# Pacing the TensorE one-hot steps of the edge loop against the progress of the GpSimd row gathers

A Trainium2 kernel in raw Bass, reviewed for correctness before it was run.

## The reference

~~~python
import numpy as np
import jax
import jax.numpy as jnp
def _softmax(x, axis=-1):
    return jax.nn.softmax(x, axis=axis)
def _gelu(x):
    return jax.nn.gelu(x, approximate=True)
def _silu(x):
    return jax.nn.silu(x)
def _sigmoid(x):
    return jax.nn.sigmoid(x)
def _layernorm(x, axis=-1, eps=1e-05):
    m = jnp.mean(x, axis=axis, keepdims=True)
    v = jnp.var(x, axis=axis, keepdims=True)
    return (x - m) / jnp.sqrt(v + eps)
def _scatter_add(tgt, idx, src, axis=0):
    return tgt.at[idx].add(src)
def _segment_sum(src, seg, n):
    return jax.ops.segment_sum(src, seg, n)
kernel_name = 'mk_gnn_preln_d2_gnn_r8_315edd'
def setup_inputs(seed: int=0):
    np.random.seed(seed)
    _w = jnp.asarray
    def _rec_inputs():
        import jax
        import jax.numpy as jnp
        _gk = jax.random.key(seed)
        x = 0.0001712 + 1 * jax.random.normal(jax.random.fold_in(_gk, 1), (12500, 16), jnp.float32)
        _s = jax.random.randint(jax.random.fold_in(_gk, 2), (200000,), 0, 12500, jnp.int32)
        _d = jax.random.randint(jax.random.fold_in(_gk, 3), (200000,), 0, 12500, jnp.int32)
        _loop = jnp.arange(12500, dtype=jnp.int32)
        src = jnp.concatenate([_s, _d, _loop])
        dst = jnp.concatenate([_d, _s, _loop])
        _o = jnp.argsort(dst, stable=True)
        src = src[_o]
        dst = dst[_o]
        edge_attr_8 = 0.000714719 + 1.00021 * jax.random.normal(jax.random.fold_in(_gk, 12), (412500, 8), jnp.float32)
        edge_weight1 = jax.random.uniform(jax.random.fold_in(_gk, 14), (412500, 1), jnp.float32, 0.0, 1)
        return (x, src, dst, edge_attr_8, edge_weight1)
    x, src, dst, edge_attr_8, edge_weight1 = _rec_inputs()
    def _L0_gnn_setup():
        import jax, jax.numpy as jnp
        import numpy as np
        N_NODES = 6250
        N_EDGES = 50000
        D = 16
        E_FEAT = 8
        N_LAYERS = 3
        BN_EPS = 1e-05
        def _nnconv(x, src, dst, edge_attr, ew, eb, rw, rb):
            W = (edge_attr @ ew + eb).reshape(edge_attr.shape[0], x.shape[1], rw.shape[1])
            xj = x[src]
            msg = jnp.einsum('ei,eio->eo', xj, W)
            agg = jax.ops.segment_sum(msg, dst, num_segments=x.shape[0])
            return agg + x @ rw + rb
        def _batchnorm(x, gamma, beta):
            mean = jnp.mean(x, axis=0)
            var = jnp.mean(jnp.square(x - mean), axis=0)
            return (x - mean) * jax.lax.rsqrt(var + BN_EPS) * gamma + beta
        key = jax.random.key(seed)
        ks = jax.random.split(key, 12)
        x = jax.random.normal(ks[0], (N_NODES, D), dtype=jnp.float32)
        edge_index = jax.random.randint(ks[1], (2, N_EDGES), 0, N_NODES, dtype=jnp.int64)
        edge_attr = jax.random.normal(ks[2], (N_EDGES, E_FEAT), dtype=jnp.float32)
        s = 0.1
        edge_w = jax.random.normal(ks[3], (N_LAYERS, E_FEAT, D * D), dtype=jnp.float32) * s
        edge_b = jax.random.normal(ks[4], (N_LAYERS, D * D), dtype=jnp.float32) * s
        root_w = jax.random.normal(ks[5], (N_LAYERS, D, D), dtype=jnp.float32) * s
        root_b = jax.random.normal(ks[6], (N_LAYERS, D), dtype=jnp.float32) * s
        bn_gamma = jnp.ones((N_LAYERS - 1, D), dtype=jnp.float32)
        bn_beta = jnp.zeros((N_LAYERS - 1, D), dtype=jnp.float32)
        pred_w = jax.random.normal(ks[7], (D, D), dtype=jnp.float32) * s
        pred_b = jax.random.normal(ks[8], (D,), dtype=jnp.float32) * s
        return {'x': x, 'edge_index': edge_index, 'edge_attr': edge_attr, 'edge_w': edge_w, 'edge_b': edge_b, 'root_w': root_w, 'root_b': root_b, 'bn_gamma': bn_gamma, 'bn_beta': bn_beta, 'pred_w': pred_w, 'pred_b': pred_b}
    _L0_gnn_all = _L0_gnn_setup()
    _L0_gnn_in = {k: v for k, v in _L0_gnn_all.items() if k in ('edge_w', 'edge_b', 'root_w', 'root_b', 'bn_gamma', 'bn_beta', 'pred_w', 'pred_b')}
    del _L0_gnn_all
    def _L1_gnn_setup():
        import jax, jax.numpy as jnp
        import numpy as np
        N_NODES = 25000
        N_RAND_EDGES = 800000
        D = 16
        key = jax.random.key(seed)
        k1, k2, k3, k4, k5, k6 = jax.random.split(key, 6)
        inputs = jax.random.normal(k1, (N_NODES, D), dtype=jnp.float32)
        src_r = jax.random.randint(k2, (N_RAND_EDGES,), 0, N_NODES, dtype=jnp.int32)
        dst_r = jax.random.randint(k3, (N_RAND_EDGES,), 0, N_NODES, dtype=jnp.int32)
        loop = jnp.arange(N_NODES, dtype=jnp.int32)
        src = jnp.concatenate([src_r, loop])
        dst = jnp.concatenate([dst_r, loop])
        E = src.shape[0]
        timestamp = jax.random.uniform(k4, (E, 1), dtype=jnp.float32)
        W = jax.random.normal(k5, (D, D), dtype=jnp.float32) * (1.0 / np.sqrt(D))
        b = jax.random.normal(k6, (D,), dtype=jnp.float32) * 0.01
        return {'inputs': inputs, 'timestamp': timestamp, 'W': W, 'b': b, 'src': src, 'dst': dst}
    _L1_gnn_all = _L1_gnn_setup()
    _L1_gnn_in = {k: v for k, v in _L1_gnn_all.items() if k in ('W', 'b')}
    del _L1_gnn_all
    return {'x': x, 'src': src, 'dst': dst, 'edge_attr_8': edge_attr_8, 'edge_weight1': edge_weight1, 'L0_gnn_edge_w': _L0_gnn_in['edge_w'], 'L0_gnn_edge_b': _L0_gnn_in['edge_b'], 'L0_gnn_root_w': _L0_gnn_in['root_w'], 'L0_gnn_root_b': _L0_gnn_in['root_b'], 'L0_gnn_bn_gamma': _L0_gnn_in['bn_gamma'], 'L0_gnn_bn_beta': _L0_gnn_in['bn_beta'], 'L0_gnn_pred_w': _L0_gnn_in['pred_w'], 'L0_gnn_pred_b': _L0_gnn_in['pred_b'], 'L1_gnn_W': _L1_gnn_in['W'], 'L1_gnn_b': _L1_gnn_in['b']}
def reference(x, src, dst, edge_attr_8, edge_weight1, L0_gnn_edge_w, L0_gnn_edge_b, L0_gnn_root_w, L0_gnn_root_b, L0_gnn_bn_gamma, L0_gnn_bn_beta, L0_gnn_pred_w, L0_gnn_pred_b, L1_gnn_W, L1_gnn_b):
    import jax
    import jax.numpy as jnp
    def _L0_gnn_ref(x, edge_index, edge_attr, edge_w, edge_b, root_w, root_b, bn_gamma, bn_beta, pred_w, pred_b):
        import jax, jax.numpy as jnp
        import numpy as np
        N_NODES = 6250
        N_EDGES = 50000
        D = 16
        E_FEAT = 8
        N_LAYERS = 3
        BN_EPS = 1e-05
        def _nnconv(x, src, dst, edge_attr, ew, eb, rw, rb):
            W = (edge_attr @ ew + eb).reshape(edge_attr.shape[0], x.shape[1], rw.shape[1])
            xj = x[src]
            msg = jnp.einsum('ei,eio->eo', xj, W)
            agg = jax.ops.segment_sum(msg, dst, num_segments=x.shape[0])
            return agg + x @ rw + rb
        def _batchnorm(x, gamma, beta):
            mean = jnp.mean(x, axis=0)
            var = jnp.mean(jnp.square(x - mean), axis=0)
            return (x - mean) * jax.lax.rsqrt(var + BN_EPS) * gamma + beta
        src, dst = (edge_index[0], edge_index[1])
        h = x
        for i in range(N_LAYERS - 1):
            h = _nnconv(h, src, dst, edge_attr, edge_w[i], edge_b[i], root_w[i], root_b[i])
            h = _batchnorm(h, bn_gamma[i], bn_beta[i])
            h = jax.nn.relu(h)
        h = _nnconv(h, src, dst, edge_attr, edge_w[-1], edge_b[-1], root_w[-1], root_b[-1])
        h = jax.nn.relu(h)
        return h @ pred_w + pred_b
    def _L1_gnn_ref(inputs, timestamp, W, b, src, dst):
        import jax, jax.numpy as jnp
        import numpy as np
        N_NODES = 25000
        N_RAND_EDGES = 800000
        D = 16
        msg = inputs[src] * timestamp
        h = jax.ops.segment_max(msg, dst, num_segments=inputs.shape[0])
        return h @ W.T + b
    edge_index = jnp.stack([src, dst])
    h = jnp.maximum(_layernorm(x, axis=-1), 0.0)
    x = x + _L0_gnn_ref(h, edge_index, edge_attr_8, L0_gnn_edge_w, L0_gnn_edge_b, L0_gnn_root_w, L0_gnn_root_b, L0_gnn_bn_gamma, L0_gnn_bn_beta, L0_gnn_pred_w, L0_gnn_pred_b)
    h = jnp.maximum(_layernorm(x, axis=-1), 0.0)
    x = x + _L1_gnn_ref(h, edge_weight1, L1_gnn_W, L1_gnn_b, src, dst)
    return x
_drawn_inputs = setup_inputs
def setup_inputs(seed=0):
    import zlib
    import numpy as np
    out = dict(_drawn_inputs(seed))
    spreads = {'L0_gnn_bn_gamma': (1.0, 0.2), 'L0_gnn_bn_beta': (0.0, 0.1)}
    factors = {'L0_gnn_root_b': 7.875, 'L1_gnn_b': 8.0}
    for name, (base, spread) in spreads.items():
        noise = np.random.default_rng([zlib.crc32(name.encode()), seed]).standard_normal(out[name].shape)
        drawn = base * np.exp(spread * noise) if base else spread * noise
        out[name] = jnp.asarray(drawn.astype(out[name].dtype))
    for name, factor in factors.items():
        out[name] = (out[name] * factor).astype(out[name].dtype)
    return out
~~~

## The kernel before

This version passed the check below.

Parts that the change does not touch are left out, as marked.

~~~python
import numpy as np
import concourse.bass as bass
from concourse import mybir
from contextlib import ExitStack
F32, BF16, F16, I32 = mybir.dt.float32, mybir.dt.bfloat16, mybir.dt.float16, mybir.dt.int32
F32R = mybir.dt.float32r
ALU = mybir.AluOpType
ACT = mybir.ActivationFunctionType
AX = mybir.AxisListType
P = 128
N, D, EF, E, LAYERS = 12500, 16, 8, 412500, 3
FB = EF + 1
ROW = FB * D
NB = -(-N // P)
NPAD = NB * P
LAST = N - (NB - 1) * P
T = 26
CHUNKS = 124
STREAM = T * CHUNKS
EPAD = P * STREAM
SLOTS = 2
GB = 7
GROUPS = NB // GB
CW = ROW + D
PER_BANK = 512 // CW
TP = 8
TH = 5
HALVES = ((0, TH), (TH, TP))
TG = T - TP
ZONES = 4
NEAR = 25
BANKS = 4
HEAD = 4
W0, W1, W2 = 104, 64, 62
PE_EDGES = TP * P
FAR = 2.0 ** 90
BIG = 1.5e38
LN_EPS = BN_EPS = 1e-5
# ... lines 39 to 44 left out
def build(nc, io):
    ctx = ExitStack()
    def sb(name, shape, dt=F32):
        return ctx.enter_context(nc.sbuf_tensor(name, shape, dt))
    def sem(name):
        return Count(ctx.enter_context(nc.semaphore(name)))
    def slots(make, name, *a):
        return [make(f"{name}{s}", *a) for s in range(SLOTS)]
    with ctx:
        conv_table = nc.dram_tensor("conv_table", (NPAD, ROW), F32, kind="Internal").ap()
        max_table = nc.dram_tensor("max_table", (NPAD, D), F32, kind="Internal").ap()
        scanned = nc.dram_tensor("scanned", (EPAD, D), F32, kind="Internal").ap()
        key_rows = nc.dram_tensor("key_rows", (CHUNKS, PE_EDGES), F16, kind="Internal").ap()
        near_rows = nc.dram_tensor("near_rows", (CHUNKS, PE_EDGES), F16, kind="Internal").ap()
# ... lines 59 to 98 left out
        G = slots(sb, "gathered", [P, T, ROW])
# ... lines 100 to 118 left out
        pT = [ctx.enter_context(nc.psum_tensor(f"pT{s}", [P, 512], F32)) for s in range(SLOTS)]
        pY = [ctx.enter_context(nc.psum_tensor(f"pY{s}", [P, 3, 512], F32)) for s in range(SLOTS)]
# ... lines 121 to 151 left out
        s_out = sem("s_out")
        tick = {e: sem(f"s_tick_{e}") for e in ("pool", "act", "dve", "pe", "sp")}
        programs = {e: [] for e in ("sync", "gpsimd", "scalar", "vector", "tensor")}
        def on(engine):
# ... lines 156 to 175 left out
        IN_ALL = s_in.n
        FIRST_ALL = bump(s_first, 16 * len(first_loads))
# ... lines 178 to 183 left out
        INIT_ALL = 2 + 2 * SLOTS
        zone_f = nears[0][0:CHUNKS, :]
        def vector_start(e):
            e.memset(ones[:, :], 1.0).then_inc(s_init.sem, 1)
            for s in range(SLOTS):
                e.memset(hs[s][:, :], 1.0).then_inc(s_init.sem, 1)
                e.memset(run[s][:, :, :], 0.0).then_inc(s_init.sem, 1)
                e.sem_inc(s_free[s].sem, 1)
                if TP < 2 * TH:
                    e.memset(xe[s][:, TP * D:], 0.0)
                e.memset(parts[s][:, NB:ZONES * NEAR, :].bitcast(F32), 0.0)
            e.memset(carry[:, D:D + 1], 1.0).then_inc(s_init.sem, 1)
# ... lines 196 to 249 left out
        credits("sp", "sync", s_runfree + s_rowsfree)
        credits("pe", "tensor", s_tr + s_mm + [s_prod])
        credits("dve", "vector", [s_pick] * BANKS)
        s_pick.n = BANKS
# ... lines 254 to 260 left out
        def norm_relu():
# ... lines 262 to 265 left out
            def vec(e):
# ... lines 267 to 275 left out
                step(e, tt(e, tmp[:, :, :], h[:, :, :], spread(stat2[:, :]), ALU.mult))
                step(e, e.tensor_scalar(h[:, :, :], tmp[:, :, :], 0.0, None, ALU.max))
            on("vector")(vec)
            def act(e):
# ... lines 280 to 286 left out
        def node_product(weights, width, out_fn, store, wait_weights=None):
# ... lines 288 to 314 left out
            def pe_turn(e, i, s):
                gate(e, "pe", s_hs[s], i + (b["hs"][s] + 1))
                e.transpose(pT[s][0:GB * D + 1, 0:P], hs[s][:, :], ident[:, :]).then_inc(s_tr[s].sem, 1)
            def pe_pair(e, i, more):
                for s in range(SLOTS):
                    gate(e, "pe", s_hT[s], i + (b["hT"][s] + 1))
                    if more:
                        pe_turn(e, i + 1, s)
                    gate(e, "pe", s_rows[s], i + b["rows"][s])
                    for n, (k, m) in enumerate(pieces):
                        ins = e.matmul(pY[s][:, n, 0:m * width], hT[s][:, :],
                                       weights[:, k * width:(k + m) * width], start=True, stop=True)
                    ins.then_inc(s_mm[s].sem, 1)
            def pe(e):
                if wait_weights is not None:
                    e.wait_ge(wait_weights[0].sem, wait_weights[1])
                for s in range(SLOTS):
                    pe_turn(e, 0, s)
                with e.Fori(0, it - 1) as i:
                    pe_pair(e, i, True)
                pe_pair(e, it - 1, False)
            on("tensor")(pe)
            def vec(e):
                with e.Fori(0, GROUPS // SLOTS) as i:
                    for s in range(SLOTS):
                        gate(e, "dve", s_mm[s], i + b["mm"][s] + 1)
                        if store:
                            gate(e, "dve", s_rowsfree[s], i + b["rf"][s])
                        for n, (k, m) in enumerate(pieces):
                            ps = pY[s][:, n, 0:m * width].rearrange("p (b c) -> p b c", c=width)
                            ins = out_fn(e, s, ps, i * SLOTS + s, k, m)
                        ins.then_inc(s_rows[s].sem, 1)
            on("vector")(vec)
            if store:
                def sp(e):
                    with e.Fori(0, it) as i:
                        for s in range(SLOTS):
                            gate(e, "sp", s_rows[s], i + b["rows"][s] + 1)
                            e.dma_start(conv_rows[:, bass.ds((i * SLOTS + s) * GB, GB), :],
                                        rows[s][:, :, :]).then_inc(store_sems[s].sem, 16)
                        for s in range(SLOTS):
                            gate(e, "sp", store_sems[s], i * 16 + 16)
                            e.sem_inc(s_rowsfree[s].sem, 1)
                    e.sem_inc(s_tab.sem, 1)
                on("sync")(sp)
                bump(s_tab)
            for cs in (s_hs, s_tr, s_hT, s_mm, s_rows) + ((s_rowsfree,) if store else ()):
                for c in cs:
                    bump(c, it)
        def pool_gather(name, table, width, steps, iters, ready):
            got = slots(sem, f"s_got_{name}")
            b_idx = [c.n for c in s_idx]
            def pool(e):
                for c, v in ready:
                    e.wait_ge(c.sem, v)
                with e.Fori(0, iters) as i:
                    for s in range(SLOTS):
                        gate(e, "pool", s_idx[s], i + (b_idx[s] + 1))
                        for t in range(steps):
                            e.indirect_dma_start(
                                out=G[s][:, t, 0:width], out_offset=None, in_=table[:, :],
                                in_offset=bass.IndirectOffsetOnAxis(ap=idx[s][:, t:t + 1], axis=0)
                            ).then_inc(got[s].sem, 16)
            on("gpsimd")(pool)
            for c in s_free + s_idx:
                bump(c, iters)
            return got
        def node_gather(name, indices, indices_ready, table, width, ready, vec_group):
            b_free = [c.n for c in s_free]
            iters = GROUPS // SLOTS
            def act(e):
                e.wait_ge(s_v.sem, indices_ready)
                with e.Fori(0, iters) as i:
                    for s in range(SLOTS):
                        gate(e, "act", s_free[s], i + b_free[s])
                        e.copy(idx[s][:, 0:GB], indices[:, bass.ds((i * SLOTS + s) * GB, GB)]
                               ).then_inc(s_idx[s].sem, 1)
            on("scalar")(act)
            got = pool_gather(name, table, width, GB, iters, ready)
            def vec(e):
                with e.Fori(0, iters) as i:
                    for s in range(SLOTS):
                        gate(e, "dve", got[s], (i + 1) * (16 * GB))
                        vec_group(e, i, s)
            on("vector")(vec)
        def load_keys(e, keyed, n, s):
            for tile, ap, k in ((keys[s], key_rows, P), (nears[s], near_rows, P)):
                e.dma_start(tile[0:k, :], ap[bass.ds(n, 1), :].to_broadcast([k, PE_EDGES])
                            ).then_inc(keyed[s].sem, 16)
        def hot_zones(e, n, s, zones, b_abs):
            at = n * (2 * ZONES) + (b_abs + zones[0] * 2)
            for k, z in enumerate(zones):
                gate(e, "act", s_abs, at + (k - 1))
                e.activation(apart[k][:, :], keys[s][:, :], ACT.Abs, bias=zone_lane[:, z:z + 1]
                             ).then_inc(s_abs.sem, 1)
            for k, z in enumerate(zones):
                gate(e, "act", s_abs, at + (k + 1))
                e.activation(hot_key[s][:, z, :], apart[k][:, :], ACT.Relu, bias=1.0, scale=-1.0
                             ).then_inc(s_abs.sem, 1)
        def hots_begin(e, keyed, i, s, b_abs):
            gate(e, "act", keyed[s], i * 32 + 32)
            hot_zones(e, i * SLOTS + s, s, (0, 1), b_abs)
        def hots_end(e, i, s, b_abs):
            hot_zones(e, i * SLOTS + s, s, (2, 3), b_abs)
            e.activation(not_near[s][:, :], nears[s][:, :], ACT.Abs,
                         bias=zone_lane[:, ZONES:ZONES + 1], scale=FAR).then_inc(s_hotk[s].sem, 1)
        def first_keys(name):
            keyed = slots(sem, f"s_keyed_{name}")
            b_hotk = [c.n for c in s_hotk]
            def sp(e):
                for s in range(SLOTS):
                    if b_hotk[s]:
                        e.wait_ge(s_hotk[s].sem, b_hotk[s])
                    load_keys(e, keyed, s, s)
                for s in range(SLOTS):
                    e.wait_ge(s_hotk[s].sem, b_hotk[s] + 1)
                    load_keys(e, keyed, SLOTS + s, s)
            on("sync")(sp)
            return keyed
        def first_hots(keyed):
            b_gath, b_abs = s_gath.n, s_abs.n
            def act(e):
                if b_gath:
                    e.wait_ge(s_gath.sem, b_gath)
                for s in range(SLOTS):
                    hots_begin(e, keyed, 0, s, b_abs)
                    hots_end(e, 0, s, b_abs)
            on("scalar")(act)
        def edges(name, table, width, attr_dram, attr_width, ready, is_max, v_parts, keyed):
            iters = CHUNKS // SLOTS
            first, last = (0, 0), (iters - 1, 1)
            b_free, b_run, b_rf, b_hotk = ([c.n for c in cs] for cs in (s_free, s_run, s_runfree, s_hotk))
            b_gath, b_pick, b_xt, b_xeT, b_prod, b_rg, b_abs = (
                c.n for c in (s_gath, s_pick, s_xt, s_xeT, s_prod, s_rowsG, s_abs))
            loaded = slots(sem, f"s_attr_{name}")
            stored = slots(sem, f"s_stored_{name}")
            def after(c):
                i, s = c
                return (i, 1) if s == 0 else (i + 1, 0)
            def number(c):
                return c[0] * SLOTS + c[1]
            def load_attr(e, c):
                i, s = c
                gate(e, "sp", s_free[s], i + b_free[s])
                e.dma_start(attr[s][:, :, 0:attr_width].rearrange("p t f -> p (t f)")
                            if attr_width == EF else attr1[s],
                            attr_dram[:, bass.ds(number(c) * T * attr_width, T * attr_width)]
                            ).then_inc(loaded[s].sem, 16)
            def run_stored(e, i, s):
                gate(e, "sp", stored[s], i * 16 + 16)
                e.sem_inc(s_runfree[s].sem, 1)
            def sp_body(e, c, more_keys, more_attr, before):
                i, s = c
                if more_keys:
                    gate(e, "sp", s_hotk[s], i + (b_hotk[s] + 2))
                    load_keys(e, keyed, number(c) + 2 * SLOTS, s)
                if more_attr:
                    load_attr(e, (i + 1, s))
                gate(e, "sp", s_run[s], i + b_run[s] + 1)
                e.dma_start(scanned_rows[:, bass.ds(number(c) * T * D, T * D)],
                            run[s][:, :, :].rearrange("p t d -> p (t d)")).then_inc(stored[s].sem, 16)
                if before is not None:
                    run_stored(e, *before)
            def sp(e):
                for s in range(SLOTS):
                    load_attr(e, (0, s))
                sp_body(e, (0, 0), True, True, None)
                sp_body(e, (0, 1), True, True, (0, 0))
                with e.Fori(1, iters - 2) as i:
                    sp_body(e, (i, 0), True, True, (i - 1, 1))
                    sp_body(e, (i, 1), True, True, (i, 0))
                sp_body(e, (iters - 2, 0), False, True, (iters - 3, 1))
                sp_body(e, (iters - 2, 1), False, True, (iters - 2, 0))
                sp_body(e, (iters - 1, 0), False, False, (iters - 2, 1))
                sp_body(e, (iters - 1, 1), False, False, (iters - 1, 0))
                run_stored(e, iters - 1, 1)
                e.sem_inc(s_tab.sem, 1)
            on("sync")(sp)
            bump(s_tab)
            def since_bank(j):
                if j >= BANKS:
                    return BANKS
                return TP + j - max(k for k in range(TP) if k % BANKS == j)
            def pe_step(e, c, j):
                i, s = c
                bank = j % BANKS
                gate(e, "pe", s_pick, number(c) * TP + (b_pick + j - since_bank(j) + 1))
                for z in range(ZONES):
                    for k, part in enumerate(parts):
                        e.matmul(pG[bank], hot_key[s][:, z, j * P:(j + 1) * P],
                                 part[:, z * NEAR:(z + 1) * NEAR, :], start=(z == 0 and k == 0), stop=False)
                e.matmul(pG[bank], not_near[s][:, j * P:(j + 1) * P], near_mask[:, :, :],
                         start=False, stop=True).then_inc(s_gath.sem, 1)
            def pe_turn(e, c, half):
                if is_max:
                    return
                a, b = HALVES[half]
                gate(e, "pe", s_pick, number(c) * TP + (b + b_pick))
                e.transpose(pT[0][0:TH * D, 0:P], xe[c[1]][:, a * D:(a + TH) * D], ident[:, :]
                            ).then_inc(s_xt.sem, 1)
            def pe_product(e, c, half):
                if is_max:
                    return
                gate(e, "pe", s_xeT, number(c) * 2 + (half + 1 + b_xeT))
                if not (c is first and half == 0 and b_rg == 0):
                    gate(e, "pe", s_rowsG, number(c) * 2 + (half + b_rg))
                for q, (k, m) in enumerate(pieces_of(half)):
                    ins = e.matmul(pE[:, q, 0:m * ROW], xeT[:, :], edge_w[:, k * ROW:(k + m) * ROW],
                                   start=True, stop=True)
                ins.then_inc(s_prod.sem, 1)
            def pe_hots(e, c):
                gate(e, "pe", s_hotk[c[1]], c[0] + (b_hotk[c[1]] + 1))
            def pe_body(e, c1, c2):
                for j in range(HEAD, HEAD + 2):
                    pe_step(e, c1, j)
                pe_turn(e, c1, 0)
                for j in range(HEAD + 2, TP - 1):
                    pe_step(e, c1, j)
                pe_product(e, c1, 0)
                pe_step(e, c1, TP - 1)
                if c2 is not None:
                    pe_hots(e, c2)
                    for j in range(2):
                        pe_step(e, c2, j)
                pe_turn(e, c1, 1)
                if c2 is not None:
                    for j in range(2, HEAD):
                        pe_step(e, c2, j)
                pe_product(e, c1, 1)
            rows_taken = [c.n for c in s_rows]
            def pe(e):
                e.wait_ge(s_v.sem, v_parts)
                for s in range(SLOTS):
                    e.wait_ge(s_rows[s].sem, rows_taken[s])
                pe_hots(e, first)
                for j in range(HEAD):
                    pe_step(e, first, j)
                pe_body(e, first, (0, 1))
                with e.Fori(0, iters - 1) as i:
                    pe_body(e, (i, 1), (i + 1, 0))
                    pe_body(e, (i + 1, 0), (i + 1, 1))
                pe_body(e, last, None)
            on("tensor")(pe)
            def act_turn(e, c, half):
                if is_max:
                    return
                gate(e, "act", s_xt, number(c) * 2 + (half + 1 + b_xt))
                gate(e, "act", s_prod, number(c) * 2 + (half + b_prod))
                e.copy(xeT[:, :], pT[0][0:TH * D, 0:P]).then_inc(s_xeT.sem, 1)
            def act_rows(e, c, half):
                if is_max:
                    return
                i, s = c
                gate(e, "act", s_free[s], i + b_free[s])
                gate(e, "act", s_prod, number(c) * 2 + (half + 1 + b_prod))
                at = TG + HALVES[half][0]
                for q, (k, m) in enumerate(pieces_of(half)):
                    ins = e.copy(G[s][:, at + k:at + k + m, :],
                                 pE[:, q, 0:m * ROW].rearrange("p (t c) -> p t c", c=ROW))
                ins.then_inc(s_rowsG.sem, 1)
            def act_body(e, c1, c2, c3):
                if c2 is not None:
                    hots_end(e, *c2, b_abs)
                act_turn(e, c1, 0)
                act_rows(e, c1, 0)
                if c3 is not None:
                    gate(e, "act", s_gath, number(c1) * TP + (TP + b_gath))
                    hots_begin(e, keyed, *c3, b_abs)
                act_turn(e, c1, 1)
                act_rows(e, c1, 1)
            def act(e):
                act_body(e, (0, 0), None, (1, 0))
                act_body(e, (0, 1), (1, 0), (1, 1))
                with e.Fori(1, iters - 1) as i:
                    act_body(e, (i, 0), (i, 1), (i + 1, 0))
                    act_body(e, (i, 1), (i + 1, 0), (i + 1, 1))
                act_body(e, (iters - 1, 0), last, None)
                act_body(e, last, None, None)
            on("scalar")(act)
            def pick(e, c, j):
                i, s = c
                gate(e, "dve", s_gath, number(c) * TP + (b_gath + j + 1))
                e.tensor_reduce(xe[s][:, j * D:(j + 1) * D], pG[j % BANKS].rearrange("p (r d) -> p d r", d=D),
                                AX.X, ALU.max).then_inc(s_pick.sem, 1)
            MARKS = 2 if is_max else 4
            base = [0]
            def body(e, c, c1, c2, got):
                i, s = c
                n = number(c)
                marks = [0]
                g = G[s]
                def mark(ins):
                    ins.then_inc(s_step.sem, 1)
                    marks[0] += 1
                    return marks[0]
                def need(k):
                    gate(e, "dve", s_step, n * MARKS + (base[0] + k))
                def next_picks(*js):
                    for j in js:
                        if c1 is not None and j < TP:
                            pick(e, c1, j)
                def head_picks(*js):
                    for j in js:
                        if c2 is not None:
                            pick(e, c2, j)
                def pool_columns_read():
                    if c2 is not None:
                        indices(e, (i + 1, s))
                def all_read():
                    e.sem_inc(s_free[s].sem, 1)
                next_picks(4, 5)
                gate(e, "dve", got[s], i * (16 * TG) + 16 * TG)
                gate(e, "dve", loaded[s], i * 16 + 16)
                if is_max:
                    by = attr1[s].unsqueeze(2).to_broadcast([P, T, D])
                    m_g = mark(tt(e, msg[:, 0:TG, :], g[:, 0:TG, 0:D], by[:, 0:TG, :], ALU.mult))
                    next_picks(6)
                    gate(e, "dve", s_pick, n * TP + (TP + b_pick))
                    m_p = mark(tt(e, msg[:, TG:T, :], xe[s][:, 0:TP * D].rearrange("p (t d) -> p t d", d=D),
                                  by[:, TG:T, :], ALU.mult))
                    need(m_g)
                    pool_columns_read()
                    next_picks(7)
                    need(m_p)
                    all_read()
                    next_picks(8, 9)
                else:
                    def product(a, b):
                        g4 = g[:, a:b, :].rearrange("p t (d f) -> p t d f", f=FB)[:, :, :, 0:EF]
                        return mark(tt(e, g4, g4, attr[s][:, a:b, :].unsqueeze(2).to_broadcast(
                            [P, b - a, D, EF]), ALU.mult))
                    def total(a, b):
                        return mark(e.tensor_reduce(
                            msg[:, a:b, :].rearrange("p t d -> p (t d)"),
                            g[:, a:b, :].rearrange("p t (d f) -> p (t d) f", f=FB), AX.X, ALU.add))
                    m_g = product(0, TG)
                    next_picks(6)
                    gate(e, "dve", s_rowsG, n * 2 + (2 + b_rg))
                    m_p = product(TG, T)
                    next_picks(7)
                    need(m_g)
                    m_tg = total(0, TG)
                    next_picks(8)
                    need(m_tg)
                    pool_columns_read()
                    need(m_p)
                    m_tp = total(TG, T)
                    next_picks(9)
                    need(m_tp)
                    all_read()
                head_picks(0)
                gate(e, "dve", s_runfree[s], i + b_rf[s])
                flags = same[:, bass.ds(n * T, T)]
                for d in range(D):
                    ins = e.tensor_tensor_scan(run[s][:, :, d], flags, msg[:, :, d],
                                               run[1 - s][:, T - 1, d:d + 1],
                                               ALU.add if is_max else ALU.mult,
                                               ALU.max if is_max else ALU.add)
                    if d == D - 1:
                        ins.then_inc(s_run[s].sem, 1)
                    if d % 8 == 7:
                        head_picks(1 + d // 8)
                head_picks(3)
                gate(e, "dve", s_run[s], i + (b_run[s] + 1))
                assert marks[0] == MARKS
            got = pool_gather(name, table, width, TG, iters, ready)
            def indices(e, c):
                i, s = c
                return e.tensor_scalar(idx[s][:, 0:TG], src[:, bass.ds(number(c) * T, TG)],
                                       0.0, None, ALU.add).then_inc(s_idx[s].sem, 1)
            def vec(e):
                base[0] = s_step.n
                for s in range(SLOTS):
                    e.wait_ge(s_free[s].sem, b_free[s])
                    indices(e, (0, s))
                for j in range(TP):
                    pick(e, (0, 0), j)
                for j in range(HEAD):
                    pick(e, (0, 1), j)
                with e.Fori(0, iters - 1) as i:
                    body(e, (i, 0), (i, 1), (i + 1, 0), got)
                    body(e, (i, 1), (i + 1, 0), (i + 1, 1), got)
                body(e, (iters - 1, 0), last, None, got)
                body(e, last, None, None, got)
                s_step.n += MARKS * CHUNKS
            on("vector")(vec)
            for cc in s_run + s_runfree + s_hotk:
                bump(cc, iters)
            bump(s_abs, CHUNKS * ZONES * 2)
            for cc in (s_gath, s_pick):
                bump(cc, CHUNKS * TP)
            if not is_max:
                for cc in (s_xt, s_xeT, s_prod, s_rowsG):
                    bump(cc, 2 * CHUNKS)
        def pieces_of(half):
            m = HALVES[half][1] - HALVES[half][0]
            return [(k, min(3, m - k)) for k in range(0, m, 3)]
        def parts_of_h():
            v = bump(s_v)
            def vec(e):
                step(e, e.tensor_copy(parts[0][:, 0:NB, :], h[:, :, :]))
                step(e, tt(e, tmp[:, :, :], h[:, :, :], parts[0][:, 0:NB, :].bitcast(F32), ALU.subtract))
                e.tensor_copy(parts[1][:, 0:NB, :], tmp[:, :, :]).then_inc(s_v.sem, 1)
            on("vector")(vec)
            return v
        attr1 = [a[:, :, :].rearrange("p t f -> p (t f)")[:, 0:T] for a in attr]
        def hand_over_vec():
            v = bump(s_v)
            on("vector")(lambda e: e.memset(sink[:, :], 0.0).then_inc(s_v.sem, 1))
            return v
        def last_of(e, level, width):
            r = rank[:, level, :]
            step(e, e.tensor_scalar(r, r, -1.0, 0.0, ALU.add, ALU.max))
            if level:
                step(e, e.scalar_tensor_tensor(r, rank[:, level - 1, :], float(width), r, ALU.mult, ALU.add))
        def compare(e, entries, blocks, nodes_of, out, room=0):
            shape = [P, blocks, entries.shape[2]]
            hit = carry_hi[:, :, :].rearrange("p b d -> p (b d)")[:, room:room + blocks * shape[2]].rearrange(
                "p (b w) -> p b w", b=blocks)
            ins = tt(e, hit, entries, nodes_of.unsqueeze(2).to_broadcast(shape), ALU.is_le)
            return ins, lambda: e.tensor_reduce(out, hit, AX.X, ALU.add)
        HALF = NB // 2
        found = [k[:, :, :].rearrange("p t c -> p (t c)").bitcast(I32)[:, 0:HALF * W1] for k in G]
        def look_up_start():
            v = bump(s_v)
            per = NB // GROUPS * 2
            def vec(e):
                for b in range(0, NB, per):
# ... lines 743 to 792 left out
        def nodes(name, is_max, ends_ready):
# ... lines 794 to 799 left out
            def vec_carry(e):
# ... lines 801 to 804 left out
                if is_max:
                    step(e, tt(e, state_row[:, 1:P], pT[0][0:D, 0:P - 1], row_m[:, 0, 1:P], ALU.mult))
                    step(e, tt(e, state_row[:, 1:P], state_row[:, 1:P], row_m[:, 3, 1:P], ALU.add))
                    step(e, e.tensor_tensor_scan(carry_row[:, :], row_m[:, 4, :], state_row[:, :], -BIG,
                                                 ALU.add, ALU.max))
                else:
                    step(e, tt(e, state_row[:, 1:P], pT[0][0:D, 0:P - 1], row_m[:, 0, 1:P], ALU.mult))
# ... lines 812 to 820 left out
            rows_b = [c.n for c in s_rows]
            def pe(e):
                e.wait_ge(s_v.sem, v0 + 1)
                e.transpose(pT[0][0:D, 0:P], state[:, :], ident[:, :]).then_inc(s_p.sem, 1)
# ... lines 825 to 834 left out
                e.matmul(pY[0][:, 2, 0:NB], head_lo[:, :], head_hi[:, :], start=True, stop=True
                         ).then_inc(s_p.sem, 1)
            on("tensor")(pe)
            def chunk(e, i, s):
                flat = agg[:, :, :].rearrange("p b d -> p (b d)")
# ... lines 840 to 843 left out
            def vec_fix(e):
# ... lines 845 to 850 left out
                if is_max:
# ... lines 852 to 855 left out
                    step(e, tt(e, tmp[:, :, :], tmp[:, :, :], spread(stat[:, :]), ALU.add))
                    step(e, tt(e, agg[:, :, :], agg[:, :, :], tmp[:, :, :], ALU.max))
                else:
                    for k in range(4):
# ... lines 860 to 863 left out
        def batch_norm(layer):
# ... lines 865 to 873 left out
            def vec(e):
# ... lines 875 to 892 left out
                step(e, tt(e, tmp[:, :, :], tmp[:, :, :], over_blocks(beta[:, layer, :]), ALU.add))
                step(e, e.tensor_scalar(h[:, :, :], tmp[:, :, :], 0.0, None, ALU.max))
            on("vector")(vec)
            def pe(e):
                for k in range(2):
                    e.wait_ge(s_v.sem, v0 + 1 + k)
                    e.matmul(pT[0][:, 0:D], ones[:, :], bn[:, 0, :], start=True, stop=True
                             ).then_inc(s_p.sem, 1)
            on("tensor")(pe)
            def act(e):
                e.wait_ge(s_v.sem, v0 + 3)
# ... lines 904 to 909 left out
        for layer in range(LAYERS):
# ... lines 911 to 941 left out
            else:
                def last_relu(e):
                    step(e, tt(e, agg[:, :, :], agg[:, :, :], root[:, :, :], ALU.add))
                    step(e, e.tensor_scalar(h[:, :, :], agg[:, :, :], 0.0, None, ALU.max))
                on("vector")(last_relu)
                publish_h()
# ... lines 948 to 967 left out
        on("vector")(to_max)
        edges("max", max_table, D, io["weight"], 1, [(max_stored, 16)], True, v_parts, keyed)
        nodes("end_max", True, ends_ready)
        def take_agg(e):
# ... lines 972 to 993 left out
def kernel(**inputs):
# ... lines 995 to 1027 left out
    arrays = {
# ... lines 1029 to 1038 left out
        "near_mask": -np.eye(P, NEAR, dtype=np.float32).astype(mybir.dt.np(BF16))[:, :, None].repeat(D, 2),
        "pe_src": streams(f["src"], 0).reshape(P, CHUNKS, T)[:, :, TG:].transpose(1, 2, 0).reshape(
            CHUNKS, PE_EDGES),
        "lanes": np.broadcast_to(order.astype(np.float32), (P, P)),
# ... lines 1043 to 1051 left out
    io = {k[3:]: nc.dram_tensor(k, v.shape, mybir.dt.from_np(v.dtype), kind="ExternalInput").ap()
          for k, v in arrays.items()}
    io["out"] = nc.dram_tensor("out", (P, NB, D), F32, kind="ExternalOutput").ap()
    build(nc, io)
    got = _run(nc, [arrays], core_ids=[0]).results[0]["out"]
    return np.asarray(got).transpose(1, 0, 2).reshape(NPAD, D)[:N]
~~~

## The change

The edge loop gathers 18 of its 26 edge columns per chunk with GpSimd indirect DMAs and builds the other 8 on TensorE from one-hot matmuls. The change spreads the eight TensorE steps over the time in which the gathers land. A new helper, `pe_pace`, makes TensorE wait before each step until a proportional share of the current chunk's gathers has arrived on `got`. The arithmetic and the data paths stay as they were.

~~~diff
--- before.py
+++ after.py
@@ -523,23 +523,31 @@
                                    start=True, stop=True)
                 ins.then_inc(s_prod.sem, 1)
             def pe_hots(e, c):
                 gate(e, "pe", s_hotk[c[1]], c[0] + (b_hotk[c[1]] + 1))
+            def pe_pace(e, c, k):
+                gathers = max(1, k * TG // TP)
+                gate(e, "pe", got[c[1]], c[0] * (16 * TG) + 16 * gathers)
             def pe_body(e, c1, c2):
                 for j in range(HEAD, HEAD + 2):
+                    pe_pace(e, c1, j - HEAD)
                     pe_step(e, c1, j)
                 pe_turn(e, c1, 0)
                 for j in range(HEAD + 2, TP - 1):
+                    pe_pace(e, c1, j - HEAD)
                     pe_step(e, c1, j)
                 pe_product(e, c1, 0)
+                pe_pace(e, c1, TP - 1 - HEAD)
                 pe_step(e, c1, TP - 1)
                 if c2 is not None:
                     pe_hots(e, c2)
                     for j in range(2):
+                        pe_pace(e, c1, TP - HEAD + j)
                         pe_step(e, c2, j)
                 pe_turn(e, c1, 1)
                 if c2 is not None:
                     for j in range(2, HEAD):
+                        pe_pace(e, c1, TP - HEAD + j)
                         pe_step(e, c2, j)
                 pe_product(e, c1, 1)
             rows_taken = [c.n for c in s_rows]
             def pe(e):
~~~

## The check

The check is the build for the chip, then a run in the instruction-level simulator with its race detector on. The run must end, and the outputs must be finite and agree with the reference within bounds. The ways it can end:

A. it passes
B. a data race: two accesses to the same memory (SBUF, PSUM or DRAM) that nothing orders, a PSUM bank conflict among them
C. a semaphore race: a wait that different increments can meet, or an increment or clear that is not ordered with a wait and can change what the wait sees
D. deadlock or hang: instructions wait on each other for ever, whether the build finds the cycle, the simulator stops, or the run times out
E. NaN or inf turns up in an output or on the way
F. wrong values: finite, but they differ from the reference by more than the check allows
G. a read of memory that was never written or still holds another tile's data, or an access out of bounds
H. the build refuses the kernel: no space, an operand or instruction that the hardware rules do not allow, or a check of the builder such as low-precision accumulation
I. the chip stops the program with an error

## The review, before the run

**What changed.** Only TensorE's instruction stream gains waits. No operand, tile, bank or increment is new. `pe_pace` waits on `got[c[1]]` for `c[0] * (16 * TG) + 16 * gathers`. With TG = 18 and TP = 8, k = 0..7 gives gathers = 1, 2, 4, 6, 9, 11, 13, 15.

**Name binding.** `got` is assigned in `edges` after `pe` is registered. The captured `b_*` bases and the `programs` lists indicate that bodies are emitted later, so the closure should find it. `on` itself is not shown.

**Deadlock.**
- Gathers of chunk n need `indices` for n, which VectorE issues in body n-2 (`pool_columns_read`). For chunks 0 and 1 it issues them before the first pick.
- PE steps 4..7 of n are picked in body n-1. Steps 0..3 of n+1, paced by gathers of n, are picked by `head_picks` in body n-1.
- Both come after the indices of n were issued, so no cycle closes.
- The pool's `ready` wait concerns a table stored before this stage. The first HEAD steps are not paced, and the last `pe_body` paces only j = 4..7.

**Values.** Every wait is at least 16, so there is no wait on zero. The largest is 61·288 + 15·16, below the 62·288 that VectorE already waits for on the same semaphore. Bases are right because `got` is fresh per `edges` call. `(i + 1)` in the wait follows expressions already used there.

**Data.**
- `pe_step` reads `hot_key`, `not_near`, `parts` and `near_mask`, and writes `pG[bank]`. All remain ordered by the waits on `s_v`, `s_rows`, `s_hotk`, `s_pick` and `s_gath`.
- TensorE does not read `G`, so an early or late pace cannot change a value or open a data race.
- VectorE still waits for the full `i * (16 * TG) + 16 * TG` before it reads `G`.
- PSUM accumulation flags and banks are unchanged.

**Semaphore meaning: the least trusted place.** `pool_gather` issues 18 `indirect_dma_start` calls for a slot back to back. Each ends in `.then_inc(got[s].sem, 16)`, with no wait between them.

They are in flight together on one semaphore. The Trainium skill's page on DMA says that up to 16 engines add their own +1 to reach a DMA's 16. It also says that an intermediate value does not tell which bytes landed, and that two DMAs in flight on one semaphore can fill each other's count. Being on the same queue does not order completions.

Take chunk (0, 0), j = 5, which waits for 32. Gathers 0 and 1 can meet it, or 0 and 2, or parts of many. The same holds for 16, 64, 96, 144, 176, 208 and 240. All these waits fall strictly inside the set of 288 increments, so none has a unique set of increments that satisfies it.

The other DMA waits that are visible avoid this:
- `got` was waited on only at whole multiples of 16·TG or 16·GB.
- `keyed` is waited on at `i * 32 + 32`, after both loads.
- `loaded` and `stored` have one DMA outstanding per wait.

Intermediate counts on `s_pick`, `s_gath` and `s_rowsG` are safe because one compute engine raises each in order. The new waits are the first on a partial DMA count. That the wait is only for pacing does not make it well defined to a detector that checks semaphores. It would pass only if the detector treats one GpSimd queue's completions as ordered, or checks memory accesses alone.

**Other.** The next round's gathers on the same slot cannot run ahead of a PE wait, because their indices come in body n, after the paced picks. Numerics and space are unchanged.

Chances: A 0.31, B 0.03, C 0.58, D 0.04, E 0.005, F 0.01, G 0.005, H 0.015, I 0.005.

Forecast: C

## The result

The version failed with a semaphore race.

~~~text
SemaphoreRace: PE (I-5915) waits for semaphore $154 s_got_conv00 >= 16, which can be met by Pool (I-1195) (incremented it to 16) and also by Pool (I-1237) (incremented it to 240): on hardware the wait may pass after either.
~~~

## The repair

A later version passed the same check. Against the failing version:

~~~diff
--- before.py
+++ after.py
@@ -139,18 +139,19 @@
         s_keys = sem("s_keys")
         s_hotk = slots(sem, "s_hotk")
         s_gath = sem("s_gath")
         s_pick = sem("s_pick")
         s_xt = sem("s_xt")
         s_xeT = sem("s_xeT")
         s_prod = sem("s_prod")
         s_rowsG = sem("s_rowsG")
         s_abs = sem("s_abs")
+        s_pace = sem("s_pace")
         s_v = sem("s_v")
         s_p = sem("s_p")
         s_a = sem("s_a")
         s_tab = sem("s_tab")
         s_out = sem("s_out")
         tick = {e: sem(f"s_tick_{e}") for e in ("pool", "act", "dve", "pe", "sp")}
         programs = {e: [] for e in ("sync", "gpsimd", "scalar", "vector", "tensor")}
         def on(engine):
             return programs[engine].append
@@ -355,28 +356,30 @@
                         for s in range(SLOTS):
                             gate(e, "sp", store_sems[s], i * 16 + 16)
                             e.sem_inc(s_rowsfree[s].sem, 1)
                     e.sem_inc(s_tab.sem, 1)
                 on("sync")(sp)
                 bump(s_tab)
             for cs in (s_hs, s_tr, s_hT, s_mm, s_rows) + ((s_rowsfree,) if store else ()):
                 for c in cs:
                     bump(c, it)
-        def pool_gather(name, table, width, steps, iters, ready):
+        def pool_gather(name, table, width, steps, iters, ready, paces=()):
             got = slots(sem, f"s_got_{name}")
             b_idx = [c.n for c in s_idx]
             def pool(e):
                 for c, v in ready:
                     e.wait_ge(c.sem, v)
                 with e.Fori(0, iters) as i:
                     for s in range(SLOTS):
                         gate(e, "pool", s_idx[s], i + (b_idx[s] + 1))
                         for t in range(steps):
+                            if t in paces:
+                                e.sem_inc(s_pace.sem, 1)
                             e.indirect_dma_start(
                                 out=G[s][:, t, 0:width], out_offset=None, in_=table[:, :],
                                 in_offset=bass.IndirectOffsetOnAxis(ap=idx[s][:, t:t + 1], axis=0)
                             ).then_inc(got[s].sem, 16)
             on("gpsimd")(pool)
             for c in s_free + s_idx:
                 bump(c, iters)
             return got
         def node_gather(name, indices, indices_ready, table, width, ready, vec_group):
@@ -440,18 +443,19 @@
                     hots_begin(e, keyed, 0, s, b_abs)
                     hots_end(e, 0, s, b_abs)
             on("scalar")(act)
         def edges(name, table, width, attr_dram, attr_width, ready, is_max, v_parts, keyed):
             iters = CHUNKS // SLOTS
             first, last = (0, 0), (iters - 1, 1)
             b_free, b_run, b_rf, b_hotk = ([c.n for c in cs] for cs in (s_free, s_run, s_runfree, s_hotk))
             b_gath, b_pick, b_xt, b_xeT, b_prod, b_rg, b_abs = (
                 c.n for c in (s_gath, s_pick, s_xt, s_xeT, s_prod, s_rowsG, s_abs))
+            b_pace = s_pace.n
             loaded = slots(sem, f"s_attr_{name}")
             stored = slots(sem, f"s_stored_{name}")
             def after(c):
                 i, s = c
                 return (i, 1) if s == 0 else (i + 1, 0)
             def number(c):
                 return c[0] * SLOTS + c[1]
             def load_attr(e, c):
                 i, s = c
@@ -519,20 +523,19 @@
                 if not (c is first and half == 0 and b_rg == 0):
                     gate(e, "pe", s_rowsG, number(c) * 2 + (half + b_rg))
                 for q, (k, m) in enumerate(pieces_of(half)):
                     ins = e.matmul(pE[:, q, 0:m * ROW], xeT[:, :], edge_w[:, k * ROW:(k + m) * ROW],
                                    start=True, stop=True)
                 ins.then_inc(s_prod.sem, 1)
             def pe_hots(e, c):
                 gate(e, "pe", s_hotk[c[1]], c[0] + (b_hotk[c[1]] + 1))
             def pe_pace(e, c, k):
-                gathers = max(1, k * TG // TP)
-                gate(e, "pe", got[c[1]], c[0] * (16 * TG) + 16 * gathers)
+                gate(e, "pe", s_pace, number(c) * TP + (b_pace + k + 1))
             def pe_body(e, c1, c2):
                 for j in range(HEAD, HEAD + 2):
                     pe_pace(e, c1, j - HEAD)
                     pe_step(e, c1, j)
                 pe_turn(e, c1, 0)
                 for j in range(HEAD + 2, TP - 1):
                     pe_pace(e, c1, j - HEAD)
                     pe_step(e, c1, j)
                 pe_product(e, c1, 0)
@@ -679,19 +682,19 @@
                                                ALU.add if is_max else ALU.mult,
                                                ALU.max if is_max else ALU.add)
                     if d == D - 1:
                         ins.then_inc(s_run[s].sem, 1)
                     if d % 8 == 7:
                         head_picks(1 + d // 8)
                 head_picks(3)
                 gate(e, "dve", s_run[s], i + (b_run[s] + 1))
                 assert marks[0] == MARKS
-            got = pool_gather(name, table, width, TG, iters, ready)
+            got = pool_gather(name, table, width, TG, iters, ready, [k * TG // TP for k in range(TP)])
             def indices(e, c):
                 i, s = c
                 return e.tensor_scalar(idx[s][:, 0:TG], src[:, bass.ds(number(c) * T, TG)],
                                        0.0, None, ALU.add).then_inc(s_idx[s].sem, 1)
             def vec(e):
                 base[0] = s_step.n
                 for s in range(SLOTS):
                     e.wait_ge(s_free[s].sem, b_free[s])
                     indices(e, (0, s))
@@ -703,18 +706,19 @@
                     body(e, (i, 0), (i, 1), (i + 1, 0), got)
                     body(e, (i, 1), (i + 1, 0), (i + 1, 1), got)
                 body(e, (iters - 1, 0), last, None, got)
                 body(e, last, None, None, got)
                 s_step.n += MARKS * CHUNKS
             on("vector")(vec)
             for cc in s_run + s_runfree + s_hotk:
                 bump(cc, iters)
             bump(s_abs, CHUNKS * ZONES * 2)
+            bump(s_pace, CHUNKS * TP)
             for cc in (s_gath, s_pick):
                 bump(cc, CHUNKS * TP)
             if not is_max:
                 for cc in (s_xt, s_xeT, s_prod, s_rowsG):
                     bump(cc, 2 * CHUNKS)
         def pieces_of(half):
             m = HALVES[half][1] - HALVES[half][0]
             return [(k, min(3, m - k)) for k in range(0, m, 3)]
         def parts_of_h():
~~~

## Which parts matter

Each of these was run through the same check:

- only the part of the repair at lines 148 to 148 (from `s_v = sem("s_v")`) of the failing version: failed with a semaphore race, as before
- only the part of the repair at lines 364 to 364 (from `def pool_gather(name, table, width, steps, iters, ready):`) of the failing version: failed with a semaphore race, as before
- the repair without its part at lines 374 to 374 (from `e.indirect_dma_start(`) of the failing version: deadlocked ("DeadlockException: Deadlock detected! / simulate(): machine quiescent with 13 timeline(s) still parked — deadlock: /   core 0 I-1192: parked on SemWait { wait: SyncWait { sync_type: semaphore, id: 106, ant_name: Some("s_idx0"), wait_mode: sem_ge_reg, wait_value: None, wait_reg: Some("Pool_tmp_1189") }, receive_overhead_ns: 8 }")
- the repair without its part at lines 528 to 529 (from `gathers = max(1, k * TG // TP)`) of the failing version: failed with a semaphore race, as before
- the repair without its part at lines 688 to 712 (from `got = pool_gather(name, table, width, TG, iters, ready)`) of the failing version: deadlocked ("DeadlockException: Deadlock detected! / simulate(): machine quiescent with 13 timeline(s) still parked — deadlock: /   core 0 I-1192: parked on SemWait { wait: SyncWait { sync_type: semaphore, id: 106, ant_name: Some("s_idx0"), wait_mode: sem_ge_reg, wait_value: None, wait_reg: Some("Pool_tmp_1189") }, receive_overhead_ns: 8 }")

## Why

**The lines at fault.** `pe_pace` makes TensorE wait on a partial count of a DMA semaphore. It has `gathers = max(1, k * TG // TP)` and `gate(e, "pe", got[c[1]], c[0] * (16 * TG) + 16 * gathers)`. The semaphore is raised in `pool_gather`, where `for t in range(steps)` issues 18 `indirect_dma_start` calls per chunk. Each ends in `.then_inc(got[s].sem, 16)`, and nothing waits between them.

**How the message arises.** `s_got_conv00` is the `got` semaphore of slot 0 in the pass named `conv0`. A wait for 16 on it exists only for `c[0] = 0` and k = 0, since k = 1 already gives 18 // 8 = 2 gathers, or 32. That is the wait before `pe_step` j = 4 of chunk (0, 0).

In the tool's run I-1195 raised the semaphore to 16, so it is gather t = 0 of that chunk. I-1237 raised it to 240 = 15 · 16, so it is gather t = 14. The numbers agree: 42 apart over 14 gathers is three per gather.

Both gathers belong to the same unrolled loop and can be in flight together. The Trainium skill's page on DMA says that nothing orders DMAs across the engines, and that two in flight on one semaphore can fill each other's count. Gather 14 could therefore supply part of the count meant for gather 0. VectorE's wait for the full `16 * TG` needs all 18 increments, so it has one meaning.

**What removes it.** The decisive line is the new body of `pe_pace`, `gate(e, "pe", s_pace, number(c) * TP + (b_pace + k + 1))`. The repair without that part failed with the race as before.

It needs a supplier. That is `if t in paces: e.sem_inc(s_pace.sem, 1)`, with the list `[k * TG // TP for k in range(TP)]` = 0, 2, 4, 6, 9, 11, 13, 15. These are eight increments per chunk, made by GpSimd in program order and in the order of `number(c)`, so each wait value has one increment that reaches it.

Without the increments, or without the part that passes the list, the run deadlocked. TensorE code stops at the pace before j = 4 of chunk (0, 0). VectorE has already issued the indices of chunks (0, 0) and (0, 1) and then stops in `pick` of j = 4, which needs that step. GpSimd comes last: it finishes two chunks and waits for the next slot-0 indices, which VectorE would issue later. The printed wait on `s_idx0` fits this.

The semaphore declaration alone, and the new parameter alone, left the race in place. They are only carriers.

**Cure or silence.** It is a cure: the waits of `pe_pace` no longer depend on a DMA count. The meaning moves a little, because `s_pace` marks how far GpSimd has come in issuing gathers, not what has landed.

**Not settled.** `bump(s_pace, CHUNKS * TP)` was removed only together with the list, so its own effect is not run. By the code, later passes would otherwise start from too low a `b_pace`. Why the tool names the increment to 240 and not another is not shown. Dropping the pacing altogether gives back the earlier version, which passed.

## On a chip

Wrong values are unlikely: TensorE does not read `G` in the edge loop, VectorE still waits for all 18 gathers, and every awaited count is reached in the end, so the wait could only pass at a different moment than meant and spoil the pacing. This rests on the code and on the Trainium skill's page on DMA, by which a partial count does not say which bytes have landed; no run on a chip is shown.

## The review in hindsight

The forecast was right. The deciding step was to set the new waits against the 18 back-to-back increments: "All these waits fall strictly inside the set of 288 increments, so none has a unique set of increments that satisfies it." The review also saw that the earlier waits on `got` used only full counts, and that harmless data would not satisfy a detector that judges semaphores.

Its worked example was j = 5 with a wait for 32, while the tool stopped at the wait for 16 one step earlier. That value was in the review's list.

Its deadlock tracing held as far as the runs show. The race is what stopped the run, and the repaired version, which keeps the waits at the same places in the code, ended. The 0.31 left on a pass rested on two ways the detector might have worked, and the run shows that neither holds here: it neither takes one GpSimd queue's completions as ordered nor looks at memory accesses alone.

## What to carry to other kernels

When a change adds a wait on a DMA semaphore, count how many DMAs can be in flight on that semaphore at that moment. A wait for only part of their increments does not say which of them have landed, and here it was reported as a semaphore race although the waiter reads none of the data. If only the progress of the issuing engine is wanted, let that engine raise a separate semaphore in program order between its DMAs, and check that increments and waits agree over every pass. Such a semaphore tells how far issuing has come, not that any data has landed.
